# A change to a kernel

A Trainium2 kernel in Tile. Each change is traced through the code before it is run; then its result is given, and at the end why.

## The inputs

The reference program's inputs, by name, type and shape:

~~~text
L0_attn_x: float32 [8, 256, 128]
L0_attn_W_q: float32 [128, 128]
L0_attn_W_k: float32 [128, 128]
L0_attn_W_v: float32 [128, 128]
L0_ffn_Wr1: float32 [128, 64]
L0_ffn_br1: float32 [64]
L0_ffn_ln_scale: float32 [64]
L0_ffn_ln_bias: float32 [64]
L0_ffn_Wr2: float32 [64, 8]
L0_ffn_br2: float32 [8]
L0_ffn_W1: float32 [8, 128, 1024]
L0_ffn_b1: float32 [8, 1024]
L0_ffn_W2: float32 [8, 512, 128]
L0_ffn_b2: float32 [8, 128]
L1_attn_conv1_w: float32 [512, 1, 5]
L1_attn_conv1_b: float32 [512]
L1_attn_conv2_w: float32 [128, 4, 5]
L1_attn_conv2_b: float32 [128]
L1_attn_ln0_g: float32 [128]
L1_attn_ln0_b: float32 [128]
L1_attn_Wq: float32 [4, 128, 128]
L1_attn_bq: float32 [4, 128]
L1_attn_Wk: float32 [4, 128, 128]
L1_attn_bk: float32 [4, 128]
L1_attn_Wv: float32 [4, 128, 128]
L1_attn_bv: float32 [4, 128]
L1_attn_lnA_g: float32 [4, 128]
L1_attn_lnA_b: float32 [4, 128]
L1_attn_W1: float32 [128, 512]
L1_attn_b1: float32 [512]
L1_attn_W2: float32 [512, 128]
L1_attn_b2: float32 [128]
L1_attn_ln2_g: float32 [128]
L1_attn_ln2_b: float32 [128]
L1_ffn_w1_w: float32 [512, 128]
L1_ffn_w1_s: float32 [512]
L1_ffn_w2_w: float32 [512, 128]
L1_ffn_w2_s: float32 [512]
L1_ffn_h1_w: float32 [512, 512]
L1_ffn_h1_s: float32 [512]
L1_ffn_h2_w: float32 [512, 512]
L1_ffn_h2_s: float32 [512]
L1_ffn_w3_w: float32 [128, 512]
L1_ffn_w3_s: float32 [128]
~~~

## The kernel

This version passes the check below.

~~~python
from contextlib import ExitStack
import numpy as np
import concourse.bass as bass
import concourse.tile as tile
from concourse import mybir
from concourse._compat import with_exitstack
from concourse.masks import make_identity
F32 = mybir.dt.float32
I32 = mybir.dt.int32
AF = mybir.ActivationFunctionType
ALU = mybir.AluOpType
AX = mybir.AxisListType
PSUM = bass.MemoryType.PSUM
P = 128
B, N, D = 8, 256, 128
T = B * N
NB = 4
TB = T // NB
NT = TB // P
BB = TB // N
E, F = 8, 512
FC = F // P
R = 64
L, NH = 4, 16
HD = D // NH
J, KW = 4, 5
PADN = N + KW - 1
CG = 32
NG = D // CG
SHIFT = 0.21
K = 2
TS = 256
SH = TS // P
NTT = T // P
NX = (K * T + E * (TS - 1)) // TS
SLOTS = NX * TS
WP = {"w1": (0, 2 * F), "w2": (2 * F, 2 * F + FC * D)}
WP["b1"] = (WP["w2"][1], WP["w2"][1] + 2 * FC)
WP["b2"] = (WP["b1"][1], WP["b1"][1] + D)
WPACK = WP["b2"][1]
HALVES = np.concatenate([np.arange(0, D, 2), np.arange(1, D, 2)])
_COLS = [
    ("conv1_b", NG), ("conv2_b", 1),
    ("bq", L), ("bk", L), ("ln0_g", 1), ("ln0_b", 1), ("lnA_g", L), ("lnA_b", L), ("fb1", FC), ("fb2", 1), ("w1_s", FC), ("w2_s", FC), ("h1_s", FC), ("h2_s", FC), ("w3_s", 1),
]
_ROWS = [
    ("br1", R), ("br2", E), ("bv", L * D), ("ln2_g", D), ("ln2_b", D),
]
_TABS = [
    ("cosT", N), ("sinT", N), ("cos", NT * D), ("ssin", NT * D), ("rot", D), ("turned", 1), ("heads", D), ("head", NH), ("rev", E),
    ("before", P), ("iota", P), ("token", NTT), ("later", E * NTT), ("full", E * T // TS),
]
def _offsets(spec):
    at, found = 0, {}
    for name, n in spec:
        found[name] = (at, at + n)
        at += n
    return found, at
COLS, N_COLS = _offsets(_COLS)
ROWS, N_ROWS = _offsets(_ROWS)
TABS, N_TABS = _offsets(_TABS)
def _tables():
    inv = np.float32(1.0) / np.float32(10000.0) ** (np.arange(0, D, 2, dtype=np.float32) / np.float32(D))
    freqs = np.repeat(np.arange(N, dtype=np.float32)[:, None] * inv[None, :], 2, axis=-1).astype(np.float32)
    cos, sin = np.cos(freqs)[:, HALVES], np.sin(freqs)[:, HALVES]
    ssin = sin * np.where(np.arange(D) < D // 2, -1.0, 1.0).astype(np.float32)
    rot = np.zeros((D, D), np.float32)
    even = np.arange(D // 2)
    rot[even + D // 2, even] = -1.0
    rot[even, even + D // 2] = 1.0
    head = (HALVES[:, None] // HD == np.arange(NH)[None, :]).astype(np.float32)
    heads = np.repeat(head, HD, axis=1) / np.float32(N)
    def every(a):
        return np.tile(np.asarray(a, np.float32), (P, 1))
    def by_token(a):
        return np.tile(a.reshape(N // P, P, D).transpose(1, 0, 2).reshape(P, -1), (1, BB))
    parts = {
        "turned": SHIFT * rot.sum(axis=0)[:, None],
        "cosT": cos.T, "sinT": sin.T, "cos": by_token(cos), "ssin": by_token(ssin), "rot": rot, "heads": heads,
        "head": head / np.float32(N), "rev": every(np.arange(E, 0, -1)),
        "before": np.triu(np.ones((P, P)), 1), "iota": every(np.arange(P)),
        "token": np.arange(NTT)[None, :] * P + np.arange(P)[:, None],
        "later": every(np.tile(np.arange(NTT) > 0, E)), "full": every(np.tile(np.arange(T // TS) * TS / N, E)),
    }
    tabs = np.concatenate([parts[n] for n, _ in _TABS], axis=1).astype(np.float32)
    return np.ascontiguousarray(tabs)
@with_exitstack
def tile_network(ctx: ExitStack, tc: tile.TileContext, a: dict, out: bass.AP):
    nc = tc.nc
    const = ctx.enter_context(tc.tile_pool(name="const", bufs=1))
    stream = ctx.enter_context(tc.tile_pool(name="stream", bufs=12))
    feat = ctx.enter_context(tc.tile_pool(name="feat", bufs=7))
    hidp = ctx.enter_context(tc.tile_pool(name="hid", bufs=5))
    small = ctx.enter_context(tc.tile_pool(name="small", bufs=6))
    psp = ctx.enter_context(tc.tile_pool(name="ps", bufs=8, space=PSUM))
    first = ctx.enter_context(ExitStack())
    once = first.enter_context(tc.tile_pool(name="once", bufs=1))
    expp = first.enter_context(tc.tile_pool(name="experts", bufs=4))
    dram = ctx.enter_context(tc.tile_pool(name="dram", bufs=1, space=bass.MemoryType.DRAM))
    tmpp = first.enter_context(tc.tile_pool(name="tmp", bufs=10))
    def res():
        return stream.tile([P, NT, D], F32, tag="res", name="res")
    def featT():
        return feat.tile([P, TB], F32, tag="featT", name="featT")
    def hidden():
        return hidp.tile([P, J * BB * PADN], F32, tag="hid", name="hid")
    def tmp():
        return tmpp.tile([P, TB], F32, tag="tmp", name="tmp")
    def ps():
        return psp.tile([P, TB], F32, tag="ps", name="ps")
    def by_tile(ap, n=NT):
        return ap.rearrange("p (i d) -> p i d", i=n)
    def load(shape, src, tag, pool=const):
        t = pool.tile(shape, F32, tag=tag, name=tag)
        nc.gpsimd.dma_start(out=t, in_=src)
        return t
    def interleaved(chains, apart=0):
        chains = list(chains)
        results, going = [None] * len(chains), list(range(len(chains)))
        turn = 0
        while going:
            turn += 1
            for i in list(going):
                if turn <= i * apart:
                    continue
                try:
                    next(chains[i])
                except StopIteration as end:
                    results[i] = end.value
                    going.remove(i)
        return results
    ident = const.tile([P, P], F32, tag="ident", name="ident")
    make_identity(nc, ident)
    ones = const.tile([P, P], F32, tag="ones", name="ones")
    nc.gpsimd.memset(ones, 1.0 / N)
    shifts = const.tile([P, P], F32, tag="shifts", name="shifts")
    nc.gpsimd.memset(shifts, SHIFT)
    minus_half = const.tile([P, NT], F32, tag="minus_half", name="minus_half")
    nc.gpsimd.memset(minus_half, -0.5)
    xs = []
    for blk in range(NB):
        x = res()
        nc.sync.dma_start(
            out=x, in_=a["x"][blk * TB : (blk + 1) * TB, :].rearrange("(i p) d -> p i d", p=P)
        )
        xs.append(x)
    wqkv = load([P, 3 * D], a["wqkv"], "wqkv", once)
    wr1 = load([P, R], a["Wr1"], "wr1", once)
    wr2 = load([R, E], a["Wr2"], "wr2", once)
    lnr = load([R, 2], a["lnr"], "lnr", once)
    cols = load([P, N_COLS], a["cols"], "cols")
    rows = load([P, N_ROWS], a["rows"].partition_broadcast(P), "rows")
    tabs = load([P, N_TABS], a["tabs"], "tabs")
    wq = load([P, L, D], a["Wq"].rearrange("l d c -> d l c"), "wq")
    wk = load([P, L, D], a["Wk"].rearrange("l d c -> d l c"), "wk")
    wv = load([P, L, D], a["Wv"].rearrange("l d c -> d l c"), "wv")
    fw1 = load([P, F], a["fW1"], "fw1")
    fw2 = load([P, FC, D], a["fW2"].rearrange("(c p) d -> p c d", p=P), "fw2")
    g1 = load([P, F], a["w1T"], "g1")
    g2 = load([P, F], a["w2T"], "g2")
    gh1 = load([P, FC, F], a["h1T"].rearrange("(c p) o -> p c o", p=P), "gh1")
    gh2 = load([P, FC, F], a["h2T"].rearrange("(c p) o -> p c o", p=P), "gh2")
    g3 = load([P, FC, D], a["w3T"].rearrange("(c p) o -> p c o", p=P), "g3")
    def col(name, i=0):
        at = COLS[name][0] + i
        return cols[:, at : at + 1]
    def row(name, i=0, n=None):
        at, end = ROWS[name]
        n = n or end - at
        return rows[:, at + i * n : at + (i + 1) * n]
    def tab(name):
        return tabs[:, TABS[name][0] : TABS[name][1]]
    taps1 = load([P, KW, J * CG], a["taps1"].rearrange("p (k m) -> p k m", k=KW), "taps1")
    taps2 = load([P, NG, KW, CG], a["taps2"].rearrange("p (g k c) -> p g k c", g=NG, k=KW), "taps2")
    def rsqrt(src, n, op, scalar):
        v = small.tile([P, n], F32, tag=f"rs_v{n}", name="rs_v")
        nc.vector.tensor_scalar(v, src, scalar, None, op)
        half = small.tile([P, n], I32, tag=f"rs_i{n}", name="rs_i")
        nc.vector.tensor_single_scalar(half, v.bitcast(I32), 1, ALU.logical_shift_right)
        y = small.tile([P, n], F32, tag=f"rs_y{n}", name="rs_y")
        nc.vector.tensor_scalar(y.bitcast(I32), half, -1.0, float(0x5F3759DF), ALU.mult, ALU.add)
        nc.vector.tensor_scalar(v, v, -0.5, None, ALU.mult)
        t = small.tile([P, n], F32, tag=f"rs_t{n}", name="rs_t")
        for _ in range(3):
            nc.vector.tensor_mul(t, y, v)
            nc.vector.tensor_mul(t, t, y)
            nc.vector.scalar_tensor_tensor(y, t, 1.5, y, ALU.add, ALU.mult)
        return y
    def layernorm(dst, src, eps):
        width = src.shape[-1]
        stats = small.tile([P, NT, 6], F32, tag="stats", name="stats")
        mv = small.tile([P, NT, 2], F32, tag="mv", name="mv")
        for i in range(NT):
            nc.vector.bn_stats(stats[:, i, :], src[:, i, :])
            nc.vector.bn_aggr(mv[:, i, :], stats[:, i, :])
        rstd = rsqrt(mv[:, :, 1], NT, ALU.add, eps)
        for i in range(NT):
            nc.vector.tensor_scalar(
                dst[:, i, :], src[:, i, :], mv[:, i, 0:1], rstd[:, i : i + 1], ALU.subtract, ALU.mult
            )
    def normalised(dst, src, eps):
        mv = small.tile([P, NT, 2], F32, tag="mv", name="mv")
        stats = small.tile([P, NT, 6], F32, tag="stats", name="stats")
        for i in range(NT):
            nc.vector.bn_stats(stats[:, i, :], src[:, i, :])
            nc.vector.bn_aggr(mv[:, i, :], stats[:, i, :])
        rstd = small.tile([P, NT], F32, tag="rstd", name="rstd")
        nc.gpsimd.tensor_scalar_add(rstd, mv[:, :, 1], eps)
        nc.gpsimd.tensor_tensor(rstd, rstd, minus_half, ALU.pow)
        shift = small.tile([P, NT], F32, tag="shift", name="shift")
        nc.vector.scalar_tensor_tensor(shift, mv[:, :, 0], -1.0, rstd, ALU.mult, ALU.mult)
        for i in range(NT):
            nc.scalar.activation(
                dst[:, i, :], src[:, i, :], AF.Identity, bias=shift[:, i : i + 1], scale=rstd[:, i : i + 1]
            )
        return dst
    def transposed(src):
        p = ps()
        for i in range(NT):
            nc.tensor.transpose(p[:, i * P : (i + 1) * P], src[:, i, :], ident)
        return p
    def to_feat(src):
        p = transposed(src)
        t = featT()
        nc.scalar.copy(t, p)
        return t
    def scaled_feat(n, g, b):
        t = featT()
        nc.scalar.activation(t, transposed(n), AF.Identity, bias=b, scale=g)
        return t
    def to_tokens(srcT):
        p = ps()
        for i in range(NT):
            nc.tensor.transpose(p[:, i * P : (i + 1) * P], srcT[:, i * P : (i + 1) * P], ident)
        return by_tile(p)
    def dense(w, src, n_in=1):
        p = ps()
        for c in range(n_in):
            nc.tensor.matmul(p, lhsT=w(c), rhs=src(c), start=(c == 0), stop=(c == n_in - 1))
        return p
    def attention0(x):
        xT = to_feat(x)
        yield
        qkv = hidden()[:, : NT * 3 * D].rearrange("p (i s d) -> p i s d", i=NT, s=3)
        sums = small.tile([P, NT, 2], F32, tag="sums", name="sums")
        for i in range(NT):
            p = ps()
            nc.tensor.matmul(p[:, : 3 * D], lhsT=xT[:, i * P : (i + 1) * P], rhs=wqkv, start=True, stop=True)
            nc.scalar.copy(qkv[:, i].rearrange("p s d -> p (s d)"), p[:, : 3 * D])
        yield
        sq = once.tile([P, NT, 2, D], F32, tag="sq", name="sq", bufs=2)
        for i in range(NT):
            nc.vector.tensor_mul(sq[:, i], qkv[:, i, 0:2, :], qkv[:, i, 0:2, :])
        nc.vector.tensor_reduce(sums, sq, AX.X, ALU.add)
        rn = rsqrt(sums.rearrange("p i s -> p (i s)"), 2 * NT, ALU.max, 1e-24)
        yield
        kv = by_tile(tmp())
        for i in range(NT):
            nc.vector.scalar_tensor_tensor(
                kv[:, i, :], qkv[:, i, 1, :], rn[:, 2 * i + 1 : 2 * i + 2], qkv[:, i, 2, :], ALU.mult, ALU.mult
            )
        feats = ps()
        tiles = NT // BB
        for b in range(BB):
            for i in range(tiles):
                nc.tensor.matmul(
                    feats[:, b * D : (b + 1) * D], lhsT=ones, rhs=kv[:, b * tiles + i, :],
                    start=(i == 0), stop=(i == tiles - 1),
                )
        yield
        s = by_tile(tmp())
        for i in range(NT):
            b = i // tiles
            nc.vector.scalar_tensor_tensor(
                s[:, i, :], qkv[:, i, 0, :], rn[:, 2 * i : 2 * i + 1], feats[:, b * D : (b + 1) * D], ALU.mult, ALU.mult
            )
        nc.vector.tensor_add(s, s, x)
        y = res()
        layernorm(y, s, 1e-5)
        return y
    xs = interleaved(attention0(x) for x in xs)
    x1 = dram.tile([T, D], F32, tag="x1", name="x1")
    for blk in range(NB):
        nc.sync.dma_start(out=x1[blk * TB : (blk + 1) * TB, :].rearrange("(i p) d -> p i d", p=P), in_=xs[blk])
    logits = once.tile([P, NB * NT, E], F32, tag="logits", name="logits")
    xTs = [to_feat(x) for x in xs]
    def router(blk):
        p = ps()[:, : NT * R].rearrange("p (i r) -> p i r", i=NT)
        for i in range(NT):
            nc.tensor.matmul(p[:, i, :], lhsT=xTs[blk][:, i * P : (i + 1) * P], rhs=wr1, start=True, stop=True)
        h = tmp()[:, : NT * R].rearrange("p (i r) -> p i r", i=NT)
        nc.vector.tensor_add(h, p, row("br1").unsqueeze(1).to_broadcast([P, NT, R]))
        yield
        hn = tmp()[:, : NT * R].rearrange("p (i r) -> p i r", i=NT)
        layernorm(hn, h, 1e-6)
        yield
        pT = ps()
        for i in range(NT):
            nc.tensor.transpose(pT[:R, i * P : (i + 1) * P], hn[:, i, :], ident)
        hT = tmp()
        nc.scalar.activation(hT[:R, :], pT[:R, :], AF.Gelu_apprx_tanh, bias=lnr[:, 1:2], scale=lnr[:, 0:1])
        yield
        pl = ps()[:, : NT * E].rearrange("p (i e) -> p i e", i=NT)
        for i in range(NT):
            nc.tensor.matmul(pl[:, i, :], lhsT=hT[:R, i * P : (i + 1) * P], rhs=wr2, start=True, stop=True)
        nc.vector.tensor_add(
            logits[:, blk * NT : (blk + 1) * NT, :], pl, row("br2").unsqueeze(1).to_broadcast([P, NT, E])
        )
    interleaved(router(blk) for blk in range(NB))
    wide = [P, NTT, E]
    def every(name):
        return once.tile(wide, F32, tag=name, name=name)
    def each(name):
        return once.tile([P, NTT], F32, tag=name, name=name)
    def spread(v):
        return v.unsqueeze(2).to_broadcast(wide)
    probs, key, rest = every("probs"), every("key"), every("rest")
    tops = once.tile([P, K, NTT, E], F32, tag="tops", name="tops")
    top1, top2 = tops[:, 0], tops[:, 1]
    m0, km, den = each("m0"), each("km"), each("den")
    share = [const.tile([P, NTT], F32, tag=f"share{k}", name=f"share{k}") for k in range(K)]
    m1, m2 = share
    rev = tab("rev").unsqueeze(1).to_broadcast(wide)
    nc.vector.tensor_reduce(m0, logits, AX.X, ALU.max)
    nc.vector.tensor_sub(probs, logits, spread(m0))
    nc.scalar.activation(probs, probs, AF.Exp)
    nc.vector.tensor_reduce(den, probs, AX.X, ALU.add)
    nc.vector.reciprocal(den, den)
    nc.vector.tensor_mul(probs, probs, spread(den))
    def top(dst, best, src):
        nc.vector.tensor_reduce(best, src, AX.X, ALU.max)
        nc.vector.tensor_tensor(key, src, spread(best), ALU.is_equal)
        nc.vector.tensor_mul(key, key, rev)
        nc.vector.tensor_reduce(km, key, AX.X, ALU.max)
        nc.vector.tensor_tensor(dst, key, spread(km), ALU.is_equal)
    top(top1, m1, probs)
    nc.vector.scalar_tensor_tensor(rest, top1, -2.0, probs, ALU.mult, ALU.add)
    top(top2, m2, rest)
    taken = once.tile([P, E, NTT], F32, tag="taken", name="taken")
    nc.vector.tensor_add(taken, top1.rearrange("p i e -> p e i"), top2.rearrange("p i e -> p e i"))
    upto = once.tile([P, E, NTT], F32, tag="upto", name="upto")
    nc.vector.tensor_tensor_scan(
        upto.rearrange("p e i -> p (e i)"), tab("later"), taken.rearrange("p e i -> p (e i)"), 0.0, ALU.mult, ALU.add
    )
    per_lane = upto[:, :, NTT - 1]
    pc = ps()
    nc.tensor.matmul(pc[:, 0:E], lhsT=ones, rhs=per_lane, start=True, stop=True)
    nc.tensor.matmul(pc[:, E : 2 * E], lhsT=tab("before"), rhs=per_lane, start=True, stop=True)
    def few(name, n=E, dt=F32):
        return once.tile([P, n], dt, tag=name, name=name)
    over = once.tile([P, E, T // TS], F32, tag="over", name="over")
    nc.vector.tensor_tensor(
        over, tab("full").rearrange("p (e j) -> p e j", e=E), pc[:, 0:E].unsqueeze(2).to_broadcast([P, E, T // TS]), ALU.is_lt
    )
    ntile, end, base = few("ntile"), few("end"), few("base")
    nc.vector.tensor_reduce(ntile, over, AX.X, ALU.add)
    nc.vector.tensor_tensor_scan(end, tab("later")[:, 1:2].to_broadcast([P, E]), ntile, 0.0, ALU.mult, ALU.add)
    nc.vector.tensor_sub(base, end, ntile)
    nc.vector.tensor_scalar(base, base, float(TS), -1.0, ALU.mult, ALU.add)
    nc.vector.tensor_add(base, base, pc[:, E : 2 * E])
    nc.vector.tensor_add(upto, upto, base.unsqueeze(2).to_broadcast([P, E, NTT]))
    at = once.tile([P, K, NTT, E], F32, tag="at", name="at")
    nc.vector.tensor_mul(at, tops, upto.rearrange("p e i -> p i e").unsqueeze(1).to_broadcast([P, K, NTT, E]))
    slot = once.tile([P, K, NTT], F32, tag="slot", name="slot")
    nc.vector.tensor_reduce(slot, at, AX.X, ALU.add)
    slots = const.tile([P, K, NTT], I32, tag="slots", name="slots")
    nc.vector.tensor_copy(slots, slot)
    ended = once.tile([P, NX, E], F32, tag="ended", name="ended")
    nc.vector.tensor_tensor(
        ended, end.unsqueeze(1).to_broadcast([P, NX, E]), tab("iota")[:, :NX].unsqueeze(2).to_broadcast([P, NX, E]), ALU.is_le
    )
    owner, owners = few("owner", NX), few("owners", NX, I32)
    nc.vector.tensor_reduce(owner, ended, AX.X, ALU.add)
    nc.vector.tensor_scalar_min(owners, owner, float(E - 1))
    F16 = mybir.dt.float16
    KN = K * NTT
    NC = SLOTS // P
    lo, hi = few("lo", KN, I32), few("hi", KN, I32)
    flat = slots.rearrange("p k i -> p (k i)")
    nc.vector.tensor_single_scalar(lo, flat, P - 1, ALU.bitwise_and)
    nc.vector.tensor_single_scalar(hi, flat, P.bit_length() - 1, ALU.logical_shift_right)
    oh_lo = hidden()[:, : KN * P // 2].bitcast(F16).rearrange("p (n s) -> p n s", n=KN)
    oh_hi = once.tile([P, KN, NC], F16, tag="oh_hi", name="oh_hi")
    token = tab("token").unsqueeze(2)
    pt = ps()
    step = NTT // 2
    for c in range(0, KN, step):
        nc.vector.tensor_tensor(
            oh_hi[:, c : c + step], hi[:, c : c + step].unsqueeze(2).to_broadcast([P, step, NC]),
            tab("iota")[:, :NC].unsqueeze(1).to_broadcast([P, step, NC]), ALU.is_equal,
        )
        nc.vector.tensor_tensor(
            oh_lo[:, c : c + step], lo[:, c : c + step].unsqueeze(2).to_broadcast([P, step, P]),
            tab("iota").unsqueeze(1).to_broadcast([P, step, P]), ALU.is_equal,
        )
        i = c % NTT
        nc.gpsimd.tensor_mul(
            oh_hi[:, c : c + step], oh_hi[:, c : c + step], token[:, i : i + step].to_broadcast([P, step, NC])
        )
        for n in range(c, c + step):
            nc.tensor.matmul(pt[:, :NC], lhsT=oh_lo[:, n, :], rhs=oh_hi[:, n, :], start=(n == 0), stop=(n == KN - 1))
    source = const.tile([P, NC], I32, tag="source", name="source")
    nc.vector.tensor_copy(source, pt[:, :NC])
    nc.vector.tensor_add(den, m1, m2)
    nc.vector.reciprocal(den, den)
    nc.vector.tensor_mul(m1, m1, den)
    nc.vector.tensor_mul(m2, m2, den)
    ys = dram.tile([SLOTS, D], F32, tag="ys", name="ys")
    def fetch(t):
        e = nc.sync.value_load(owners[0:1, t : t + 1], min_val=0, max_val=E - 1)
        w = expp.tile([P, WPACK], F32, tag="w", name="w", bufs=3)
        nc.sync.dma_start(out=w, in_=a["experts"][bass.ds(e, 1)].rearrange("o p c -> (o p) c"))
        xg = expp.tile([P, SH, D], F32, tag="xg", name="xg")
        for j in range(SH):
            nc.gpsimd.indirect_dma_start(
                out=xg[:, j, :], out_offset=None, in_=x1,
                in_offset=bass.IndirectOffsetOnAxis(ap=source[:, t * SH + j : t * SH + j + 1], axis=0),
            )
        return w, xg
    def expert(t, w, xg):
        def part(name, at, n):
            return w[:, WP[name][0] + at : WP[name][0] + at + n]
        p = ps()
        for j in range(SH):
            nc.tensor.transpose(p[:, j * P : (j + 1) * P], xg[:, j, :], ident)
        xT = tmp()[:, :TS]
        nc.scalar.copy(xT, p[:, :TS])
        yield
        g = hidden()[:, : FC * TS].rearrange("p (c t) -> p c t", c=FC)
        for c in range(FC):
            p = ps()
            for half in (1, 0):
                nc.tensor.matmul(
                    p[:, half * TS : (half + 1) * TS], lhsT=part("w1", half * F + c * P, P), rhs=xT, start=True, stop=True
                )
            gl = tmp()[:, :TS]
            nc.scalar.activation(gl, p[:, TS : 2 * TS], AF.Gelu_apprx_tanh, bias=part("b1", FC + c, 1))
            nc.vector.scalar_tensor_tensor(g[:, c, :], p[:, :TS], part("b1", c, 1), gl, ALU.add, ALU.mult)
        yield
        p = ps()
        for j in range(SH):
            for c in range(FC):
                nc.tensor.matmul(
                    p[:, j * D : (j + 1) * D], lhsT=g[:, c, j * P : (j + 1) * P], rhs=part("w2", c * D, D),
                    start=(c == 0), stop=(c == FC - 1),
                )
        y = by_tile(tmp()[:, : SH * D], SH)
        nc.vector.tensor_add(
            y, p[:, : SH * D].rearrange("p (j d) -> p j d", j=SH), part("b2", 0, D).unsqueeze(1).to_broadcast([P, SH, D])
        )
        nc.sync.dma_start(out=ys[t * TS : (t + 1) * TS, :].rearrange("(j p) d -> p j d", p=P), in_=y)
    interleaved((expert(t, *fetch(t)) for t in range(NX)), apart=1)
    def finish_experts(blk):
        got = pairp.tile([P, NT, K, D], F32, tag="got", name="got")
        for i in range(NT):
            for k in range(K):
                nc.gpsimd.indirect_dma_start(
                    out=got[:, i, k, :], out_offset=None, in_=ys,
                    in_offset=bass.IndirectOffsetOnAxis(ap=slots[:, k, blk * NT + i : blk * NT + i + 1], axis=0),
                )
        s = by_tile(tmp())
        for i in range(NT):
            n = blk * NT + i
            nc.vector.scalar_tensor_tensor(s[:, i, :], got[:, i, 0, :], m1[:, n : n + 1], xs[blk][:, i, :], ALU.mult, ALU.add)
            nc.vector.scalar_tensor_tensor(s[:, i, :], got[:, i, 1, :], m2[:, n : n + 1], s[:, i, :], ALU.mult, ALU.add)
        yield
        y = normalised(res(), s, 1e-5)
        yield
        return y
    first.close()
    tmpp = ctx.enter_context(tc.tile_pool(name="tmp1", bufs=21))
    pairp = ctx.enter_context(tc.tile_pool(name="pairs", bufs=2))
    tiles = NT // BB
    per_batch = [P, BB, N]
    def by_batch(ap):
        return ap.rearrange("p (b n) -> p b n", b=BB)
    def conv(x):
        xp = tmpp.tile([P, BB, PADN], F32, tag="xp", name="xp", bufs=4)
        h1 = hidden().rearrange("p (g b n) -> p g b n", g=NG, b=BB)
        for t in (xp, h1):
            nc.vector.memset(t[..., 0:2], 0.0)
            nc.vector.memset(t[..., N + 2 : N + 4], 0.0)
        nc.scalar.copy(xp[:, :, 2 : N + 2], by_batch(transposed(x)))
        yield
        pg = [ps() for _ in range(NG)]
        for k in range(KW):
            for g in range(NG):
                rows = slice(g * CG, (g + 1) * CG)
                nc.tensor.matmul(
                    pg[g], lhsT=taps1[rows, k, :], rhs=xp[rows, :, k : k + N],
                    start=(k == 0), stop=(k == KW - 1), tile_position=(g * CG, 0),
                )
        for g in range(NG):
            nc.scalar.activation(h1[:, g, :, 2 : N + 2], by_batch(pg[g]), AF.Gelu, bias=col("conv1_b", g))
        yield
        p = ps()
        for k in range(KW):
            for g in range(NG):
                nc.tensor.matmul(
                    p[g * CG : (g + 1) * CG, :], lhsT=taps2[:, g, k, :], rhs=h1[:, g, :, k : k + N],
                    start=(k == 0), stop=(k == KW - 1), tile_position=(0, g * CG),
                )
        sT = tmp()
        nc.vector.scalar_tensor_tensor(by_batch(sT), by_batch(p), col("conv2_b"), xp[:, :, 2 : N + 2], ALU.add, ALU.add)
        yield
        n = normalised(by_tile(tmp()), to_tokens(sT), 1e-12)
        yield
        return scaled_feat(n, col("ln0_g"), col("ln0_b"))
    cosT = tab("cosT").unsqueeze(1).to_broadcast(per_batch)
    sinT = tab("sinT").unsqueeze(1).to_broadcast(per_batch)
    HD2 = D // 2
    def linear_attention(l, hT):
        pk = dense(lambda _: wk[:, l, :], lambda _: hT)
        kT = tmp()
        ksum = small.tile([P, BB], F32, tag="ksum", name="ksum")
        for b in range(BB):
            at = slice(b * N, (b + 1) * N)
            nc.scalar.activation(kT[:, at], pk[:, at], AF.Gelu, bias=col("bk", l), accum_out=ksum[:, b : b + 1])
        pv = ps()
        for i in range(NT):
            nc.tensor.matmul(
                pv[:, i * D : (i + 1) * D], lhsT=hT[:, i * P : (i + 1) * P], rhs=wv[:, l, :], start=True, stop=True
            )
        v = by_tile(tmp())
        nc.vector.tensor_add(v, by_tile(pv), row("bv", l, D).unsqueeze(1).to_broadcast([P, NT, D]))
        q = tmp()
        nc.scalar.activation(q, dense(lambda _: wq[:, l, :], lambda _: hT), AF.Gelu, bias=col("bq", l))
        means = small.tile([P, BB, NH], F32, tag="means", name="means")
        nc.vector.scalar_tensor_tensor(
            means, ksum.unsqueeze(2).to_broadcast([P, BB, NH]), SHIFT * N,
            tab("head").unsqueeze(1).to_broadcast([P, BB, NH]), ALU.add, ALU.mult,
        )
        yield
        kp = by_tile(ps())
        for i in range(NT):
            nc.tensor.transpose(kp[:, i, :], kT[:, i * P : (i + 1) * P], ident)
        kr, ks = by_tile(tmp()), by_tile(tmp())
        nc.vector.scalar_tensor_tensor(kr, kp, SHIFT, by_tile(tab("cos")), ALU.add, ALU.mult)
        for mine, other in ((slice(0, HD2), slice(HD2, D)), (slice(HD2, D), slice(0, HD2))):
            nc.vector.scalar_tensor_tensor(
                ks[:, :, mine], kp[:, :, other], SHIFT, by_tile(tab("ssin"))[:, :, mine], ALU.add, ALU.mult
            )
        nc.vector.tensor_add(kr, kr, ks)
        yield
        qr, qs = tmp(), tmp()
        pq = dense(lambda _: tab("rot"), lambda _: q)
        nc.vector.scalar_tensor_tensor(by_batch(qr), by_batch(q), SHIFT, cosT, ALU.add, ALU.mult)
        nc.vector.scalar_tensor_tensor(by_batch(qs), by_batch(pq), tab("turned"), sinT, ALU.add, ALU.mult)
        nc.vector.tensor_add(qr, qr, qs)
        pkv = ps()
        for b in range(BB):
            for i in range(tiles):
                t = b * tiles + i
                nc.tensor.matmul(
                    pkv[:, b * D : (b + 1) * D], lhsT=kr[:, t, :], rhs=v[:, t, :], start=(i == 0), stop=(i == tiles - 1)
                )
        kvh = tmpp.tile([P, BB, D], F32, tag="kvh", name="kvh", bufs=4)
        nc.vector.tensor_mul(
            kvh, pkv[:, : BB * D].rearrange("p (b d) -> p b d", b=BB),
            tab("heads").unsqueeze(1).to_broadcast([P, BB, D]),
        )
        pd, pr, po = ps(), ps(), ps()
        nc.tensor.matmul(
            pd[:, : NT * NH], lhsT=shifts, rhs=means.unsqueeze(2).to_broadcast([P, BB, tiles, NH]), start=True, stop=False
        )
        for i in range(NT):
            nc.tensor.matmul(
                pd[:, i * NH : (i + 1) * NH], lhsT=q[:, i * P : (i + 1) * P], rhs=means[:, i // tiles, :],
                start=False, stop=(i == NT - 1),
            )
        z = small.tile([P, NT * NH], F32, tag="z", name="z")
        nc.vector.tensor_scalar_add(z, pd[:, : NT * NH], 1e-6)
        nc.vector.reciprocal(z, z)
        yield
        for i in range(NT):
            nc.tensor.matmul(
                po[:, i * P : (i + 1) * P], lhsT=qr[:, i * P : (i + 1) * P], rhs=kvh[:, i // tiles, :],
                start=True, stop=True,
            )
        s = tmp()
        nc.vector.tensor_mul(
            s.rearrange("p (h d) -> p h d", d=HD), po.rearrange("p (h d) -> p h d", d=HD),
            z.unsqueeze(2).to_broadcast([P, NT * NH, HD]),
        )
        for i in range(NT):
            nc.tensor.transpose(pr[:, i * P : (i + 1) * P], hT[:, i * P : (i + 1) * P], ident)
        nc.vector.tensor_add(s, pr, s)
        yield
        s = by_tile(s)
        n = normalised(s, s, 1e-12)
        yield
        return scaled_feat(n, col("lnA_g", l), col("lnA_b", l))
    def ffn(hT, x):
        f = hidden()[:, : FC * TB].rearrange("p (c t) -> p c t", c=FC)
        for c in range(FC):
            p = dense(lambda _: fw1[:, c * P : (c + 1) * P], lambda _: hT)
            nc.scalar.activation(f[:, c, :], p, AF.Gelu, bias=col("fb1", c))
        xb = by_tile(tmp())
        nc.gpsimd.tensor_add(xb, x, row("ln2_b").unsqueeze(1).to_broadcast([P, NT, D]))
        yield
        p = dense(lambda c: fw2[:, c, :], lambda c: f[:, c, :], FC)
        sT = tmp()
        nc.vector.scalar_tensor_tensor(sT, p, col("fb2"), hT, ALU.add, ALU.add)
        yield
        n = normalised(by_tile(tmp()), to_tokens(sT), 1e-12)
        nc.vector.tensor_mul(n, n, row("ln2_g").unsqueeze(1).to_broadcast([P, NT, D]))
        nc.vector.tensor_add(n, n, xb)
        yield
        n = normalised(n, n, 1e-5)
        yield
        return to_feat(n)
    def gated(xT):
        h = hidden()[:, : FC * TB].rearrange("p (c t) -> p c t", c=FC)
        for c in range(FC):
            p1 = dense(lambda _: g1[:, c * P : (c + 1) * P], lambda _: xT)
            p2 = dense(lambda _: g2[:, c * P : (c + 1) * P], lambda _: xT)
            t = tmp()
            nc.scalar.activation(t, p1, AF.Silu, scale=col("w1_s", c))
            nc.vector.scalar_tensor_tensor(h[:, c, :], p2, col("w2_s", c), t, ALU.mult, ALU.mult)
        return h
    def deeper(h, w, scale):
        o = hidden()[:, : FC * TB].rearrange("p (c t) -> p c t", c=FC)
        for c in range(FC):
            p = dense(lambda i: w[:, i, c * P : (c + 1) * P], lambda i: h[:, i, :], FC)
            nc.scalar.activation(o[:, c, :], p, AF.Gelu, scale=col(scale, c))
        return o
    def last(blk, xT):
        h = gated(xT)
        h = deeper(h, gh1, "h1_s")
        h = deeper(h, gh2, "h2_s")
        sT = tmp()
        nc.vector.scalar_tensor_tensor(
            sT, dense(lambda c: g3[:, c, :], lambda c: h[:, c, :], FC), col("w3_s"), xT, ALU.mult, ALU.add
        )
        y = normalised(res(), to_tokens(sT), 1e-5)
        nc.sync.dma_start(
            out=out[blk * TB : (blk + 1) * TB, :].rearrange("(i p) d -> p i d", p=P), in_=y
        )
    def rest_of_block(blk):
        x = yield from finish_experts(blk)
        hT = yield from conv(x)
        yield
        for l in range(L):
            hT = yield from linear_attention(l, hT)
            yield
        xT = yield from ffn(hT, x)
        last(blk, xT)
    interleaved((rest_of_block(blk) for blk in range(NB)), apart=1)
def _laid_out(v):
    def by_col(x):
        return x.reshape(-1, P).T
    def by_group(x):
        return np.moveaxis(x, (2, 1), (0, 1)).reshape(P, -1)
    cols = {
        "conv1_b": by_group(v["L1_attn_conv1_b"].reshape(NG, CG, J)),
        "conv2_b": v["L1_attn_conv2_b"].reshape(P, 1),
        "bq": by_col(v["L1_attn_bq"][:, HALVES]), "bk": by_col(v["L1_attn_bk"][:, HALVES]),
        "ln0_g": by_col(v["L1_attn_ln0_g"]), "ln0_b": by_col(v["L1_attn_ln0_b"]),
        "lnA_g": by_col(v["L1_attn_lnA_g"]), "lnA_b": by_col(v["L1_attn_lnA_b"]),
        "fb1": by_col(v["L1_attn_b1"]), "fb2": by_col(v["L1_attn_b2"]),
        "w1_s": by_col(v["L1_ffn_w1_s"]), "w2_s": by_col(v["L1_ffn_w2_s"]), "h1_s": by_col(v["L1_ffn_h1_s"]),
        "h2_s": by_col(v["L1_ffn_h2_s"]), "w3_s": by_col(v["L1_ffn_w3_s"]),
    }
    experts = np.concatenate(
        [
            v["L0_ffn_W1"],
            v["L0_ffn_W2"].reshape(E, FC, P, D).transpose(0, 2, 1, 3).reshape(E, P, FC * D),
            v["L0_ffn_b1"].reshape(E, 2 * FC, P).transpose(0, 2, 1),
            np.repeat(v["L0_ffn_b2"][:, None, :], P, axis=1),
        ],
        axis=2,
    )
    rows = {
        "br1": v["L0_ffn_br1"], "br2": v["L0_ffn_br2"], "bv": v["L1_attn_bv"],
        "ln2_g": v["L1_attn_ln2_g"], "ln2_b": v["L1_attn_ln2_b"],
    }
    c = np.arange(CG)
    taps1 = np.zeros((NG, CG, KW, J, CG), np.float32)
    taps1[:, c, :, :, c] = v["L1_attn_conv1_w"].reshape(NG, CG, J, KW).transpose(1, 0, 3, 2)
    taps2 = np.zeros((J, CG, NG, KW, CG), np.float32)
    taps2[:, c, :, :, c] = v["L1_attn_conv2_w"].reshape(NG, CG, J, KW).transpose(1, 2, 0, 3)
    return {
        "taps1": taps1.reshape(P, -1), "taps2": taps2.reshape(P, -1),
        "x": v["L0_attn_x"].reshape(T, D),
        "wqkv": np.concatenate([v["L0_attn_W_q"].T, v["L0_attn_W_k"].T, v["L0_attn_W_v"].T], axis=1),
        "Wr1": v["L0_ffn_Wr1"], "Wr2": v["L0_ffn_Wr2"],
        "lnr": np.stack([v["L0_ffn_ln_scale"], v["L0_ffn_ln_bias"]], axis=1),
        "cols": np.concatenate([cols[n] for n, _ in _COLS], axis=1),
        "rows": np.concatenate([rows[n].reshape(-1) for n, _ in _ROWS]),
        "tabs": _tables(), "experts": experts,
        "Wq": v["L1_attn_Wq"][:, :, HALVES], "Wk": v["L1_attn_Wk"][:, :, HALVES], "Wv": v["L1_attn_Wv"],
        "fW1": v["L1_attn_W1"], "fW2": v["L1_attn_W2"],
        "w1T": v["L1_ffn_w1_w"].T, "w2T": v["L1_ffn_w2_w"].T, "h1T": v["L1_ffn_h1_w"].T,
        "h2T": v["L1_ffn_h2_w"].T, "w3T": v["L1_ffn_w3_w"].T,
    }
def kernel(**inputs):
    import concourse.bacc as _bacc
    from concourse.bass_utils import run_bass_kernel_spmd as _run
    nc = _bacc.Bacc("TRN2", target_bir_lowering=False, num_devices=1)
    arrays, aps = {}, {}
    for name, x in _laid_out({n: np.asarray(x) for n, x in inputs.items()}).items():
        x = np.ascontiguousarray(x)
        arrays[f"in_{name}_dram"] = x
        aps[name] = nc.dram_tensor(f"in_{name}_dram", x.shape, mybir.dt.from_np(x.dtype), kind="ExternalInput").ap()
    out = nc.dram_tensor("out_0_dram", (T, D), F32, kind="ExternalOutput").ap()
    with tile.TileContext(nc) as tc:
        tile_network(tc, aps, out)
    r = _run(nc, [arrays], core_ids=[0])
    return r.results[0]["out_0_dram"].reshape(B, N, D)
~~~

## The check

Each version is built for the chip and then run in the instruction-level simulator with its race detector on. The run must end, and the outputs must be finite and agree with the reference within bounds. A version can fail by a data race, a semaphore race, a deadlock, NaN or inf, wrong values, a read of memory that it has not written, or a refusal by the build. The simulator fills memory that was never written with NaN and refuses most reads of bytes that still belong to an earlier tile. Tile gives a tile its slot at its first write; tiles of one tag take their slots in the order in which the code first writes them, while other ready work may be reordered; a deadlock over slots is found when the kernel is built. The race detector takes semaphore waits and drains, with what follows from them, as order. Queue order serves between TensorE's matmuls and transposes, except in the row-tile case below; on another engine it does not order a compute instruction's write after an earlier compute instruction's read, whatever the distance. It also counts as data races, when nothing orders them, two engines on one PSUM bank and 32-partition quadrant, reads included; two matmuls from different row tiles of one tiling mode into one bank and quadrant; and two Pool instructions in which different Q7 cores both read or both write the same 16 partitions, the cores being counted from each operand's start partition. A wait on an engine's compute instruction covers its earlier compute instructions. Most reads of SBUF or PSUM bytes last written under another tensor's name are refused, padding included.

## Change 1, to the kernel above

~~~diff
--- before.py
+++ after.py
@@ -48,7 +48,7 @@
 ]
 _TABS = [
     ("cosT", N), ("sinT", N), ("cos", NT * D), ("ssin", NT * D), ("rot", D), ("turned", 1), ("heads", D), ("head", NH), ("rev", E),
-    ("before", P), ("iota", P), ("token", NTT), ("later", E * NTT), ("full", E * T // TS),
+    ("before", P), ("iota", P), ("token", K * NTT), ("spare", 1), ("later", E * NTT), ("full", E * T // TS),
 ]
 def _offsets(spec):
     at, found = 0, {}
@@ -79,7 +79,8 @@
         "cosT": cos.T, "sinT": sin.T, "cos": by_token(cos), "ssin": by_token(ssin), "rot": rot, "heads": heads,
         "head": head / np.float32(N), "rev": every(np.arange(E, 0, -1)),
         "before": np.triu(np.ones((P, P)), 1), "iota": every(np.arange(P)),
-        "token": np.arange(NTT)[None, :] * P + np.arange(P)[:, None],
+        "token": np.concatenate([s * (np.arange(NTT)[None, :] * P + np.arange(P)[:, None] + 1) for s in (1, -1)], axis=1),
+        "spare": K * T + np.arange(P)[:, None],
         "later": every(np.tile(np.arange(NTT) > 0, E)), "full": every(np.tile(np.arange(T // TS) * TS / N, E)),
     }
     tabs = np.concatenate([parts[n] for n, _ in _TABS], axis=1).astype(np.float32)
@@ -393,19 +394,28 @@
             oh_lo[:, c : c + step], lo[:, c : c + step].unsqueeze(2).to_broadcast([P, step, P]),
             tab("iota").unsqueeze(1).to_broadcast([P, step, P]), ALU.is_equal,
         )
-        i = c % NTT
         nc.gpsimd.tensor_mul(
-            oh_hi[:, c : c + step], oh_hi[:, c : c + step], token[:, i : i + step].to_broadcast([P, step, NC])
+            oh_hi[:, c : c + step], oh_hi[:, c : c + step], token[:, c : c + step].to_broadcast([P, step, NC])
         )
         for n in range(c, c + step):
             nc.tensor.matmul(pt[:, :NC], lhsT=oh_lo[:, n, :], rhs=oh_hi[:, n, :], start=(n == 0), stop=(n == KN - 1))
     source = const.tile([P, NC], I32, tag="source", name="source")
-    nc.vector.tensor_copy(source, pt[:, :NC])
+    size = few("size", NC)
+    nc.vector.tensor_scalar(size, pt[:, :NC], -1.0, -1.0, ALU.mult, ALU.add)
+    nc.vector.scalar_tensor_tensor(size, pt[:, :NC], 1.0, size, ALU.subtract, ALU.max)
+    nc.vector.tensor_scalar_max(source, size, 0.0)
+    kth, spare = few("kth", NC), few("spare", NC)
+    nc.vector.tensor_scalar(kth, pt[:, :NC], 0.0, float(T), ALU.is_lt, ALU.mult)
+    nc.vector.tensor_scalar(spare, pt[:, :NC], 0.0, tab("spare"), ALU.is_equal, ALU.mult)
+    nc.vector.tensor_add(kth, kth, spare)
+    dest = const.tile([P, NC], I32, tag="dest", name="dest")
+    nc.vector.tensor_add(dest, kth, source)
     nc.vector.tensor_add(den, m1, m2)
     nc.vector.reciprocal(den, den)
     nc.vector.tensor_mul(m1, m1, den)
     nc.vector.tensor_mul(m2, m2, den)
-    ys = dram.tile([SLOTS, D], F32, tag="ys", name="ys")
+    ys = dram.tile([K * T + P, D], F32, tag="ys", name="ys")
+    scattered = []
     def fetch(t):
         e = nc.sync.value_load(owners[0:1, t : t + 1], min_val=0, max_val=E - 1)
         w = expp.tile([P, WPACK], F32, tag="w", name="w", bufs=3)
@@ -448,16 +458,20 @@
         nc.vector.tensor_add(
             y, p[:, : SH * D].rearrange("p (j d) -> p j d", j=SH), part("b2", 0, D).unsqueeze(1).to_broadcast([P, SH, D])
         )
-        nc.sync.dma_start(out=ys[t * TS : (t + 1) * TS, :].rearrange("(j p) d -> p j d", p=P), in_=y)
+        for j in range(SH):
+            put = nc.gpsimd.indirect_dma_start(
+                out=ys, out_offset=bass.IndirectOffsetOnAxis(ap=dest[:, t * SH + j : t * SH + j + 1], axis=0),
+                in_=y[:, j, :], in_offset=None,
+            )
+            for other in scattered:
+                tc.declare_no_dep(put.ins, other.ins, reason="disjoint rows")
+            scattered.append(put)
     interleaved((expert(t, *fetch(t)) for t in range(NX)), apart=1)
     def finish_experts(blk):
         got = pairp.tile([P, NT, K, D], F32, tag="got", name="got")
-        for i in range(NT):
-            for k in range(K):
-                nc.gpsimd.indirect_dma_start(
-                    out=got[:, i, k, :], out_offset=None, in_=ys,
-                    in_offset=bass.IndirectOffsetOnAxis(ap=slots[:, k, blk * NT + i : blk * NT + i + 1], axis=0),
-                )
+        for k in range(K):
+            at = k * T + blk * TB
+            nc.sync.dma_start(out=got[:, :, k, :], in_=ys[at : at + TB, :].rearrange("(i p) d -> p i d", p=P))
         s = by_tile(tmp())
         for i in range(NT):
             n = blk * NT + i
~~~

### Trace

1. Inventory of the hunks.
 - `_TABS`: "token" widens from NTT to K*NTT columns, and "spare" adds one column, so `tabs` gains 17 columns (68 bytes per partition).
 - `_tables`: token values become ±(token+1), and "spare" is K*T + p.
 - Routing: `token` is sliced by `c` instead of `c % NTT`. New tiles `size`, `kth`, `spare` go in `once` and `dest` in `const`, with several Vector reads of `pt`. `ys` has K*T+P rows.
 - `expert`: one Sync store becomes two Pool scatters into `ys`, with `declare_no_dep` against every earlier scatter.
 - `finish_experts`: eight indirect gathers become two plain Sync loads.

2. Constants. T = 2048, NTT = 16, K = 2, KN = 32, NX = (4096+2040)//256 = 23, SLOTS = 5888, NC = 46. "token" is [128, 32] and "spare" is [128, 1], so both match their widths. `_offsets` recomputes the columns, and `_tables` concatenates its parts in the same `_TABS` order.

3. Are the one-hot products exact in F16? The largest magnitude is 15*128+127+1 = 2048, which F16 holds exactly, and the negative side is the same. With step = 8, c takes 0, 8, 16, 24.
 - c = 0 uses token columns 0..7, positive, for k = 0.
 - c = 16 uses columns 16..23, negative, for k = 1.
 - c = 24 ends at column 32.
 `flat` is `"p k i -> p (k i)"`, so n = k*16+i agrees with the sign. Slots are unique, so `pt` holds one signed value or 0.

4. Decoding of `pt`.
 - pt = +5: `size` = -6, then max(4, -6) = 4; `source` = 4, `kth` = 0, `spare` = 0, `dest` = 4.
 - pt = -5: `size` = 4, then max(-6, 4) = 4; `kth` = 2048, `dest` = 2052.
 - pt = 0: `size` = -1 both times, `source` = 0, `kth` = 0, `spare` = 4096+p, `dest` = 4096+p.
 The largest index is 4096+127 = 4223, and `ys` has 4224 rows, so nothing leaves the tensor. Padding slots read x1 row 0, which is written.

5. Are the operands legal? Each new Vector instruction has one PSUM tensor input. `tab("spare")` is a [P, 1] pointer scalar in SBUF. `nc.vector.tensor_add(dest, kth, source)` mixes F32 and I32 inputs; the Vector engine converts integer inputs to fp32, exact below 2^24, and the existing `is_equal` of I32 `hi` against F32 "iota" is the same mixture. Each new tile is written before it is read. The in-place `size` reads and writes the same element.

6. Space. Added per partition: 3*184 + 184 + 68 = 804 bytes. Summing the first phase: const about 52.8 KB, stream 24576, feat 14336, hid 41600, small about 4.7 KB, once about 20.5 KB, experts 24160, tmp 20480. That is about 203 KB against about 212,800 bytes, a margin near 10 KB. No refusal there.

7. Does the reader find the right rows? `got[:, :, k, :]` loads rows k*T + blk*512 + i*128 + p, token order for choice k. Every row below 4096 is the destination of exactly one occupied slot, so all are written at some time. `m1` weights k = 0 and `m2` weights k = 1. The arithmetic is right if the order holds.

8. Could moving the store from Sync to Pool stop the slots? `interleaved` lists its chains, so all 23 `fetch` calls come before any `expert` step. Previously the stores sat behind the weight loads on Sync; now the scatters sit behind the `xg` gathers on Pool. The scatters add no new slot tag: `y` still comes from `tmp`, released when its reads end. Tile may take other ready work first, so a scatter can overtake a gather that lacks a slot. No cycle appears from the printed lines.

9. Is one scatter free of repeated indices? Column `t * SH + j` carries 128 indices. Occupied slots give distinct k*T+token, and empty ones give 4096+p with p distinct. So each DMA names each row once.

10. Are two scatters disjoint, as `reason="disjoint rows"` states? For rows below 4096, yes. For spare rows, partition p always gets 4096+p, whichever column is empty. The empty slots number 5888-4096 = 1792, and only 128 spare rows serve them. By counting, some row is written by at least 1792/128 = 14 different scatters. This is true for any routing, so the claim is false on every input.

11. What orders those overlapping writes? The first trip t = 0 has nothing before j = 0, then j = 1 is declared independent of it. In a middle trip, t = 11, each put is declared independent of the 22 or more before it. The last put, t = 22, j = 1, is declared independent of 45. So the WAW edge Tile would have made is removed for all pairs.
 All puts are issued from Pool, but the Trainium skill's DMA page says two DMAs through the same engine are not ordered, a later one possibly completing before an earlier one has written; only the completion semaphore orders them.

12. Does some other wait order every such pair? Reuse of a `tmp` slot of `y` waits for an earlier scatter to complete, so distant trips may be ordered that way. Within one trip, j = 0 and j = 1 read the same `y`, and no slot is reused between them.
 A tail of 256 or more wholly empty slots beyond the last used tile makes both columns of a trip all spare. With total tiles used below 23, t = 22 does this: `dest` is 4096..4223 for j = 0 and again for j = 1. Twenty-three tiles are needed only with nearly worst-case remainders. Both scatters then write the same 128 DRAM rows back to back with no wait between them. A detector that took the whole of `ys` as each scatter's footprint would see a conflict too.

13. The reader again. The two loads depend on the scatters, and how Tile keeps 46 writers that are declared mutually independent is not in the printed lines. If it keeps only the latest one, earlier scatters would be a further unordered pair. This is not needed for the finding.

14. Weighing. Values, space, indices and operands close. The spare rows are never read, so numbers stay right, but step 12 leaves two writes to the same DRAM bytes with the ordering edge removed on purpose. The likely first failure is a data race on `ys` rows 4096 and up. What remains open is whether the detector exempts scatters of one Pool queue; the stated rules give no such exemption.

Verdict before the run: it fails with a data race (chance of passing: 24 in 100).

### Result

The version failed with a data race.

~~~text
RaceCondition: Single-core race (core 0)
WRITE(ys_874) without proper synchronization with prior op WRITE(ys_874) that updates DMASW3_49 to 80, but this WRITE only waited on DMASW3_49 >= 64. Both are SDMA packets (numbered per (queue, engine) ring, over the whole run, in the order their producers registered them): prior is packet #35 on SWDGE queue 0 (qPoolDynamic) engine 1; current is packet #36 on SWDGE queue 0 (qPoolDynamic) engine 1: same ring (engine 1), but no packet from #35 up to (not including) #36 carries DMB or WB, and a bit on the later packet itself orders nothing before it. Remedy: DMB or WB on the earlier packet (or on [cut]
Prior Instruction I-1384 :  PL DMACopy wait:S[DVE_49]>=378 out=[dt.float32@ys_874_set:[[128, 4224], [1, 128]]] in=[dt.float32@tmp_1380_set:[[512, 128], [1, 128]], dt.int32@dest_868_set+2:[[46, 128], [1, 1]], R[Pool_last_index_1382]] queue=qPoolDynamic mode=Copy oob_is_err=True cce_op=AluOpType.bypass single_packet=False ant_dge_precooked=False  update:S[DMASW3_49]+=16
Current Instruction I-1387 :  PL DMACopy wait:S[DMASW4_49]>=64 out=[dt.float32@ys_874_set:[[128, 4224], [1, 128]]] in=[dt.float32@tmp_1380_set+128:[[512, 128], [1, 128]], dt.int32@dest_868_set+3:[[46, 128], [1, 1]], R[Pool_last_index_1385]] queue=qPoolDynamic mode=Copy oob_is_err=True cce_op=AluOpType.bypass single_packet=False ant_dge_precooked=False  update:S[DMASW4_49]+=16
~~~

## Trying a fix

Steps 10 to 12 found it. `dest_868_set+2` (I-1384) and `+3` (I-1387) are trip t = 1; the latter waits only on DMASW4_49, not for DMASW3_49 to reach 80. The message is cut. The repair tried here restores the edges that `declare_no_dep` removed.

~~~diff
--- before.py
+++ after.py
@@ -416,5 +416,4 @@
     nc.vector.tensor_mul(m2, m2, den)
     ys = dram.tile([K * T + P, D], F32, tag="ys", name="ys")
-    scattered = []
     def fetch(t):
         e = nc.sync.value_load(owners[0:1, t : t + 1], min_val=0, max_val=E - 1)
@@ -460,11 +459,8 @@
         )
         for j in range(SH):
-            put = nc.gpsimd.indirect_dma_start(
+            nc.gpsimd.indirect_dma_start(
                 out=ys, out_offset=bass.IndirectOffsetOnAxis(ap=dest[:, t * SH + j : t * SH + j + 1], axis=0),
                 in_=y[:, j, :], in_offset=None,
             )
-            for other in scattered:
-                tc.declare_no_dep(put.ins, other.ins, reason="disjoint rows")
-            scattered.append(put)
     interleaved((expert(t, *fetch(t)) for t in range(NX)), apart=1)
     def finish_experts(blk):
~~~

Without the declarations each of the 46 scatters should wait for the one before it to complete, whatever rows it names. The loads of `got` then follow the last scatter and, through it, all others, which also closes step 13. Space and values do not change. The risk is the Pool order: a waiting scatter holds back later gathers of `xg`, and a slot deadlock would appear at the build. No printed line closes such a cycle, so this weighs little. Chance of passing: 87 in 100.

The patched version passed the check.

The pass confirms that the declarations were the fault and that the build finds no slot deadlock; the patched version was not run on a chip. The patch cures the race but adds more order than needed: scatters that share no row now wait for one another too. It gives up the overlap that the change declared between scatters, and keeps the scatters and the plain loads. No other printed line declares independence.

## Why change 1 failed

The rule that decides the case is in the message and in the Trainium skill's DMA page: two DMAs through one engine are not ordered by their queue, so two writes of one row need a wait. Before the change each Sync store had its own rows of `ys`.

On a chip this collision should do no harm (not run): `finish_experts` loads only rows below 4096, each with one writer, so the loser is never read.

The trace in hindsight. The forecast was right. Step 10 decided it, by counting 1792 empty slots against 128 spare rows; step 11 showed that the declaration drops the edge for every pair. One detail is false: step 5 says that each new Vector instruction has one PSUM tensor input, but only four of the seven read `pt`; the limit is at most one, so its conclusion stands. Step 12 worked its example at t = 22, j = 0 and 1; the message names the two scatters of trip t = 1. It prints the whole of `ys` as the output of both, so it does not show which rows met; that spare rows repeat between scatters rests on the count of step 10. The result settles step 14's doubt: scatters on one Pool queue get no exemption. Step 13 rested on unprinted behaviour of Tile, and neither run shown here settles it: the failing run stopped at an earlier pair, and the patched version no longer declares its scatters independent. The numbers that matter recount correctly: 2048 is exact in F16, the largest `dest` is 4223, and 804 bytes were added.

To carry over. When a change declares scatters independent because their rows are disjoint, count the distinct dummy rows against all padding slots across every scatter, not just within one; one queue does not order their writes.
